# A change to a kernel

A Trainium2 kernel in raw Bass. Each change is traced through the code before it is run; then its result is given, and at the end why.

## The reference

~~~python
import numpy as np
import jax
import jax.numpy as jnp
def _softmax(x, axis=-1):
    return jax.nn.softmax(x, axis=axis)
def _gelu(x):
    return jax.nn.gelu(x, approximate=True)
def _silu(x):
    return jax.nn.silu(x)
def _sigmoid(x):
    return jax.nn.sigmoid(x)
def _layernorm(x, axis=-1, eps=1e-05):
    m = jnp.mean(x, axis=axis, keepdims=True)
    v = jnp.var(x, axis=axis, keepdims=True)
    return (x - m) / jnp.sqrt(v + eps)
def _scatter_add(tgt, idx, src, axis=0):
    return tgt.at[idx].add(src)
def _segment_sum(src, seg, n):
    return jax.ops.segment_sum(src, seg, n)
kernel_name = 'mk_macaron_d1_jaxref_r4_7e7b45'
def setup_inputs(seed: int=0):
    np.random.seed(seed)
    _w = jnp.asarray
    def _L0_attn_setup():
        import jax, jax.numpy as jnp
        import numpy as np
        DT = 0.01
        DAMP_MIN = 0.0005
        BATCH, SEQ, D_IN, N_STATE = (16, 512, 256, 128)
        key = jax.random.key(seed)
        k1, k2, k3, k4, k5 = jax.random.split(key, 5)
        u = jax.random.normal(k1, (BATCH, SEQ, D_IN), jnp.float32)
        A_real = jnp.minimum(jax.random.normal(k2, (N_STATE,), jnp.float32) * 0.1 - DAMP_MIN, -DAMP_MIN)
        A_imag = jax.random.normal(k3, (N_STATE,), jnp.float32)
        B = jax.random.normal(k4, (N_STATE, D_IN), jnp.float32) * 0.02
        C = jax.random.normal(k5, (D_IN, N_STATE), jnp.float32) * 0.02
        return {'u': u, 'A_real': A_real, 'A_imag': A_imag, 'B': B, 'C': C}
    _L0_attn_in = _L0_attn_setup()
    def _L0_ffn_setup():
        import jax, jax.numpy as jnp
        import numpy as np
        B, S, D, E, F = (2, 512, 256, 8, 1024)
        key = jax.random.key(seed)
        ks = jax.random.split(key, 4)
        return {'hidden_states': jax.random.normal(ks[0], (B, S, D), dtype=jnp.float32), 'Wr': jax.random.normal(ks[1], (D, E), dtype=jnp.float32) * (1.0 / np.sqrt(D)), 'W1': jax.random.normal(ks[2], (E, D, F), dtype=jnp.float32) * (1.0 / np.sqrt(D)), 'b1': jnp.zeros((E, F), dtype=jnp.float32), 'W2': jax.random.normal(ks[3], (E, F, D), dtype=jnp.float32) * (1.0 / np.sqrt(F)), 'b2': jnp.zeros((E, D), dtype=jnp.float32)}
    _L0_ffn_in = _L0_ffn_setup()
    _d = {'L0_attn_u': _L0_attn_in['u'], 'L0_attn_A_real': _L0_attn_in['A_real'], 'L0_attn_A_imag': _L0_attn_in['A_imag'], 'L0_attn_B': _L0_attn_in['B'], 'L0_attn_C': _L0_attn_in['C'], 'L0_ffn_Wr': _L0_ffn_in['Wr'], 'L0_ffn_W1': _L0_ffn_in['W1'], 'L0_ffn_b1': _L0_ffn_in['b1'], 'L0_ffn_W2': _L0_ffn_in['W2'], 'L0_ffn_b2': _L0_ffn_in['b2']}
    _x0 = _d['L0_attn_u']
    _d['L0_attn_u'] = jax.random.normal(jax.random.fold_in(jax.random.key(seed), 1), (1, 4096, 256), dtype=_x0.dtype)
    del _x0
    return _d
def reference(L0_attn_u, L0_attn_A_real, L0_attn_A_imag, L0_attn_B, L0_attn_C, L0_ffn_Wr, L0_ffn_W1, L0_ffn_b1, L0_ffn_W2, L0_ffn_b2):
    def _L0_attn_ref(u, A_real, A_imag, B, C):
        import jax, jax.numpy as jnp
        import numpy as np
        DT = 0.01
        DAMP_MIN = 0.0005
        BATCH, SEQ, D_IN, N_STATE = (16, 512, 256, 128)
        dt = jnp.float32(DT)
        a = (A_real + 1j * A_imag).astype(jnp.complex64)
        denom = 1.0 - dt / 2 * a
        a_disc = (1.0 + dt / 2 * a) / denom
        B_disc = jnp.sqrt(dt) * B.astype(jnp.complex64) / denom[:, None]
        Bu = jnp.einsum('btd,nd->tbn', u, B_disc)
        def step(h, bu_t):
            h = a_disc * h + bu_t
            return (h, h)
        h0 = jnp.zeros((u.shape[0], a.shape[0]), jnp.complex64)
        _, hs = jax.lax.scan(step, h0, Bu)
        y = jnp.einsum('tbn,dn->btd', hs.real, C)
        return y
    def _L0_ffn_ref(hidden_states, Wr, W1, b1, W2, b2):
        import jax, jax.numpy as jnp
        import numpy as np
        B, S, D, E, F = (2, 512, 256, 8, 1024)
        b, s, d = hidden_states.shape
        e = Wr.shape[1]
        x = hidden_states.reshape(b * s, d)
        router_logits = x @ Wr
        router_probs = jax.nn.softmax(router_logits, axis=-1)
        expert_idx = jnp.argmax(router_probs, axis=-1)
        p_max = jnp.max(router_probs, axis=-1, keepdims=True)
        def expert_mlp(w1, bb1, w2, bb2):
            h = jax.nn.gelu(x @ w1 + bb1, approximate=False)
            return h @ w2 + bb2
        outs = jax.vmap(expert_mlp)(W1, b1, W2, b2)
        onehot = jax.nn.one_hot(expert_idx, e, dtype=x.dtype)
        next_states = jnp.einsum('te,etd->td', onehot, outs)
        out = p_max * next_states
        return out.reshape(b, s, d)
    x = L0_attn_u
    x = x + 0.5 * _L0_ffn_ref(_layernorm(x, axis=-1), L0_ffn_Wr, L0_ffn_W1, L0_ffn_b1, L0_ffn_W2, L0_ffn_b2)
    x = x + _L0_attn_ref(_layernorm(x, axis=-1), L0_attn_A_real, L0_attn_A_imag, L0_attn_B, L0_attn_C)
    x = x + 0.5 * _L0_ffn_ref(_layernorm(x, axis=-1), L0_ffn_Wr, L0_ffn_W1, L0_ffn_b1, L0_ffn_W2, L0_ffn_b2)
    return x
_drawn_inputs = setup_inputs
def setup_inputs(seed=0):
    import zlib
    import numpy as np
    out = dict(_drawn_inputs(seed))
    spreads = {'L0_ffn_b1': (0.0, 0.279), 'L0_ffn_b2': (0.0, 0.1)}
    factors = {}
    for name, (base, spread) in spreads.items():
        noise = np.random.default_rng([zlib.crc32(name.encode()), seed]).standard_normal(out[name].shape)
        drawn = base * np.exp(spread * noise) if base else spread * noise
        out[name] = jnp.asarray(drawn.astype(out[name].dtype))
    for name, factor in factors.items():
        out[name] = (out[name] * factor).astype(out[name].dtype)
    return out
~~~

## The kernel

This version passes the check below. Parts that the changes do not touch are left out, as marked.

~~~python
from contextlib import ExitStack
import concourse.bass as bass
from concourse import mybir
F32 = mybir.dt.float32
F16 = mybir.dt.float16
BF16 = mybir.dt.bfloat16
I32 = mybir.dt.int32
U32 = mybir.dt.uint32
U8 = mybir.dt.uint8
ALU = mybir.AluOpType
ACT = mybir.ActivationFunctionType
AX = mybir.AxisListType.X
ABSMAX = bass.bass_isa.ReduceOp.absmax
P = 128
T = 4096
D = 256
DC = D // P
E = 8
F = 1024
FC = F // P
N = 128
NJ = T // P
CH = 512
CT = CH // P
NC = T // CH
NT = NJ + E - 1
NTE = NT + NT % 2
XS = 6
XW = D + 8
YW = D + E + 1
GR = 8
RING = 6
EPS = 1e-5
DT = 0.01
BIG = 8192.0
HALF = T / 2.0
SX = 2.0 ** 10
TOP = 2.0 ** 14
HB = float(D)
EXPONENT = 0x7F800000
TINY = 1e-30
WE = DC * F
WB = 2 * WE * 2
LAG = 4
NW = 2 * E
OGR = 4
WARM = 42
KEEP = 16
class Chain:
    def __init__(self, engine, sem):
        self.engine, self.sem, self.n = engine, sem, 0
    def link(self, instruction):
        instruction.then_inc(self.sem, 1)
        self.n += 1
        self.engine.wait_ge(self.sem, self.n)
def macaron(nc, A):
    u, out = A["L0_attn_u"][0], A["out"][0]
    x1_dram = nc.dram_tensor("x_after_ffn1", [T, XW], F32, kind="Internal").ap()
    rec_dram = {ph: nc.dram_tensor(f"records_{ph}", [T, 4], F32, kind="Internal").ap() for ph in (1, 2)}
    x2_dram = nc.dram_tensor("x_after_ssm", [T, D], F32, kind="Internal").ap()
    ctx = ExitStack()
    with ctx:
        def sb(name, shape, dt=F32):
            return ctx.enter_context(nc.sbuf_tensor(name, shape, dt))
        def sem(name):
            return ctx.enter_context(nc.semaphore(name))
        ARENA = 15872
        big = sb("weights_arena", [P, 2 * E * WB + 4 * ARENA], U8)
        iota_r = sb("iota_r", [P, P])
        part = sb("part", [P, 1])
        part_i = sb("part_i", [P, 1], I32)
        iota_i = sb("iota_i", [P, P], I32)
        ident = sb("ident", [P, P])
        upto = sb("upto", [P, P], BF16)
        mark = sb("mark", [P, P], BF16)
        ones = sb("ones", [P, P], BF16)
        one = sb("one", [P, 1])
# ... lines 78 to 96 left out
        wmag = bound[:, 0:NW]
        wscale = sb("wscale", [P, NW])
        gtop = sb("gtop", [P, 1])
        gall = sb("gall", [P, NW + E])
        xscale = sb("xscale", [P, E])
# ... lines 102 to 118 left out
        eid = sb("eid", [P, NT], I32)
        def view(at, *shape, dt=F32):
            size = 1
            for s in shape:
                size *= s
            words = size // 2 if dt in (F16, BF16) else size
            assert at + words <= ARENA
            a = big[:, 2 * E * WB + 4 * at:2 * E * WB + 4 * (at + words)].bitcast(dt)
            names = "abcd"[:len(shape)]
            if len(shape) == 1:
                return a
            return a.rearrange("p (" + " ".join(names) + ") -> p " + " ".join(names),
                               **{n: s for n, s in zip(names, shape)})
        xall = view(0, NC, CT, D)
        xt = [view(8192 + k * DC * CH, DC, CH) for k in range(2)]
# ... lines 134 to 147 left out
        og = [view(6144 + k * XW, XW) for k in range(OGR)]
        xg = [view(8192 + k * D, D) for k in range(RING)]
        xng = [view(9728 + k * D, D) for k in range(2)]
        xts = [view(10240 + k * 256, 2, DC, P, dt=F16) for k in range(2)]
        xs = [view(k * CT * XW, CT, XW) for k in range(XS)]
        uns = [view(6336 + k * CT * D, CT, D) for k in range(2)]
        uts = [view(8384 + k * DC * CH, DC, CH) for k in range(2)]
# ... lines 155 to 161 left out
        psum = ctx.enter_context(nc.psum_tensor("banks", [P, 8, 512], F32))
        bank = [psum[:, k, :] for k in range(8)]
# ... lines 164 to 167 left out
        iota_done = sem("iota_done")
# ... lines 169 to 204 left out
        S = {}
        for ph in (1, 2):
            S[ph] = {k: sem(f"{k}_{ph}") for k in (
                "diff exps onehot counts rec_ready rec_stored pos row rowused sorted_sb owned b2in xn turned "
                "xt_hi xt m1 gelu h_hi hsplit m2 o_chain o").split()}
            S[ph]["gath"] = [sem(f"gath{k}_{ph}") for k in range(RING)]
            S[ph]["scat"] = [sem(f"scat{k}_{ph}") for k in range(RING)]
        sx0 = [sem(f"s_load0_{i}") for i in range(CT)]
        sx = [sem(f"s_load{k}") for k in range(XS)]
        s_store = [sem(f"s_store{k}") for k in range(XS)]
        s_un, s_ut, s_uts, s_g, s_in, s_hr, s_y, s_x2 = (
# ... lines 216 to 219 left out
        x1_chunks = x1_dram.rearrange("(p n i) d -> n p i d", p=P, i=CT)
        x2_chunks = x2_dram.rearrange("(p n i) d -> n p i d", p=P, i=CT)
        def in_slot(k):
            return len(range(k, NT, RING))
        def loads(n):
            return n // XS + (n % XS > 0)
        def weight_parts(e, which):
            a = big[:, (2 * e + which) * WB:(2 * e + which + 1) * WB].bitcast(F16)
            if which == 0:
                a = a.rearrange("p (h w) -> p h w", h=2)
            else:
                a = a.rearrange("p (f h d) -> p h f d", f=FC, h=2)
            return a[:, 0], a[:, 1]
        def raw(e, which):
            a = big[:, (2 * e + which + LAG) * WB:(2 * e + which + LAG + 1) * WB].bitcast(F32)
            return a if which == 0 else a.rearrange("p (f d) -> p f d", f=FC)
        namef = view(15104, 2, 2, NJ)
        braw = view(14336, D)
        craw = view(14592, DC, N)
        b1raw = view(14848, P)[0:E * FC]
        araw = sb("araw", [P, 2])
        NPAR = 6
        block = ctx.enter_context(nc.Block())
        @block.sync
        def _(sp):
            def load_x(c):
                sp.dma_start(xall[:, c], u_chunks[c]).then_inc(xload[c], 16)
            load_x(0)
            sp.dma_start(wr[:], A["L0_ffn_Wr"].rearrange("(c p) e -> p c e", p=P)).then_inc(par_in, 16)
            sp.dma_start(araw[:, 0:1], A["L0_attn_A_real"].unsqueeze(1)).then_inc(par_in, 16)
            sp.dma_start(araw[:, 1:2], A["L0_attn_A_imag"].unsqueeze(1)).then_inc(par_in, 16)
            sp.dma_start(braw, A["L0_attn_B"]).then_inc(par_in, 16)
            sp.dma_start(craw, A["L0_attn_C"].rearrange("(c p) n -> p c n", p=P)).then_inc(par_in, 16)
            sp.dma_start(b1raw, A["L0_ffn_b1"].rearrange("e (c p) -> (e c) p", p=P)).then_inc(par_in, 16)
            for c in (1, 2):
                load_x(c)
            for e in range(E):
                for c in {1: (3, 4, 5), 2: (6, 7)}.get(e, ()):
                    load_x(c)
                if e >= E - 2:
                    sp.wait_ge(a_t, (e - E + 3) * NC // 2)
                    sp.wait_ge(a_stats, (e - E + 3) * NC // 2)
                for which, W in enumerate((W1, W2)):
                    at = (2 * e + which + LAG) * WB
                    sp.dma_start(big[:, at:at + WB].bitcast(F32).rearrange("p (c f) -> p c f", c=W.shape[2]), W[e]) \
                        .then_inc(wload[2 * e + which], 16)
            def load_b2(ph):
                sp.wait_ge(S[ph]["sorted_sb"], 2)
                if ph == 1:
                    sp.wait_ge(w_lo, 2 * (E - 2) + 2)
                else:
                    for k in range(XS):
                        sp.wait_ge(s_store[k], 16 * len(range(k, NC, XS)))
                sp.dma_start(b2b, A["L0_ffn_b2"].rearrange("e d -> (e d)").partition_broadcast(P)) \
                    .then_inc(S[ph]["b2in"], 16)
            def store_records(ph):
                sp.wait_ge(S[ph]["rec_ready"], 1)
                sp.dma_start(rec_dram[ph].rearrange("(p j) k -> p j k", p=P), records[:]).then_inc(S[ph]["rec_stored"], 16)
            store_records(1)
            load_b2(1)
            for k in range(RING):
                sp.wait_ge(S[1]["scat"][k], 16 * in_slot(k))
            for i in range(CT):
                sp.dma_start(xs[0][:, i, :], x1_chunks[0][:, i, :]).then_inc(sx0[i], 16)
            for i in range(CT):
                sp.wait_ge(sx0[i], 16)
            for c in range(1, XS):
                sp.dma_start(xs[c], x1_chunks[c]).then_inc(sx[c], 16)
            for c in range(NC):
                sp.wait_ge(s_x2, c + 1)
                sp.dma_start(x2_chunks[c], xs[c % XS][:, :, 0:D]).then_inc(s_store[c % XS], 16)
                new = c + XS
                if new < NC:
                    sp.wait_ge(s_store[new % XS], 16 * (new // XS))
                    sp.wait_ge(s_sq, c * CT + CT)
                    sp.dma_start(xs[new % XS], x1_chunks[new]).then_inc(sx[new % XS], 16)
            store_records(2)
            load_b2(2)
            for k in range(RING):
                sp.wait_ge(S[2]["scat"][k], 16 * in_slot(k))
        @block.gpsimd
        def _(pool):
            chain = Chain(pool, pool_chain)
            pool.iota(iota_i[:], [[1, P]], base=0, channel_multiplier=0).then_inc(iota_done, 1)
            pool.iota(part_i[:], [[0, 1]], base=0, channel_multiplier=1).then_inc(iota_done, 1)
            pool.memset(mhalf[:], -0.5).then_inc(iota_done, 1)
            pool.wait_ge(iota_done, 3)
            pool.wait_ge(rho_in, 1)
            pool.tensor_tensor(ev[:, 13:14], ev[:, 12:13], mhalf[:, 0:1], ALU.pow).then_inc(rho_out, 1)
            pool.wait_ge(a_ve, 1)
            chain.link(pool.tensor_tensor(rstd, xve, mhalf[:], ALU.pow))
            pool.tensor_tensor(shift, xneg, rstd, ALU.mult).then_inc(a_nb, 1)
            def ffn(ph, src, dst):
                s = S[ph]
                table = src
                pool.wait_ge(s["sorted_sb"], 1)
                if ph == 2:
                    for k in range(XS):
                        pool.wait_ge(s_store[k], 16 * len(range(k, NC, XS)))
                def fetch(q):
                    k = q % RING
                    if q >= RING:
                        pool.wait_ge(s["o"], q - RING + 1)
                    for to, source, index in ((xg[k], table, 0), (recf[:, k, :], rec_dram[ph], 2 - ph)):
                        if q == 0 and to is not xg[0]:
                            pool.wait_ge(s["sorted_sb"], 2)
                            pool.wait_ge(s["rec_stored"], 16)
                        pool.indirect_dma_start(to, None, source, bass.IndirectOffsetOnAxis(
                            ap=sorti[:, q, index:index + 1].bitcast(U32), axis=0)).then_inc(s["gath"][k], 16)
                def scatter(q):
                    pool.wait_ge(s["o"], q + 1)
                    o = og[q % OGR] if ph == 1 else og[q % OGR][:, 0:D]
                    if ph == 1:
                        pool.wait_ge(o_stat, q + 1)
                    pool.indirect_dma_start(dst, bass.IndirectOffsetOnAxis(ap=sorti[:, q, 2:3].bitcast(U32), axis=0),
                                            o, None, bounds_check=T - 1, oob_is_err=False) \
                        .then_inc(s["scat"][q % RING], 16)
                for q in range(RING):
                    fetch(q)
                for q in range(NT):
                    scatter(q)
                    if q + RING < NT:
                        fetch(q + RING)
            ffn(1, u, x1_dram)
            for c in range(NC):
                pool.wait_ge(s_ve, c + 1)
                pool.tensor_tensor(rstd[:, c * CT:(c + 1) * CT], ve1[:], mhalf[:, 0:CT], ALU.pow).then_inc(s_pow, 1)
            for some in (slice(0, (NC - 2) * CT), slice((NC - 2) * CT, NJ)):
                pool.wait_ge(s_sq, some.stop)
                chain.link(pool.tensor_scalar(ve2[:, some], ssq[:, some], 1.0 / D, EPS, ALU.mult, ALU.add))
                chain.link(pool.tensor_tensor(rstd[:, some], ve2[:, some], mhalf[:, some], ALU.pow))
                pool.tensor_tensor(shift[:, some], nm2[:, some], rstd[:, some], ALU.mult).then_inc(s_rstd, 1)
            ffn(2, x2_dram, out)
        @block.scalar
        def _(act):
            def turned_x(c):
                act.wait_ge(a_t, c + 1)
                if c >= 2:
                    act.wait_ge(a_lg, c - 1)
                for d in range(DC):
                    last = act.copy(xt[c % 2][:, d, :], bank[2 * (c % 2) + d][:])
                last.then_inc(a_xt, 1)
            def row_sums(e, which):
                act.wait_ge(wload[2 * e + which], 16)
                src = raw(e, which)
                to = dump if which == 0 else dump.rearrange("p (f d) -> p f d", f=FC)
                n = 2 * e + which
                if n:
                    act.wait_ge(w_sum, n)
                act.activation(to, src, ACT.Abs, accum_out=wsum[:, n:n + 1]).then_inc(w_sum, 1)
            def high_part(e, which):
                hi, lo = weight_parts(e, which)
                n = 2 * e + which
                act.wait_ge(w_sc, e + 1)
                if e >= 2:
                    act.wait_ge(w_lo, n - LAG + 1)
                act.activation(hi, raw(e, which), ACT.Copy, scale=wscale[:, n:n + 1]).then_inc(w_hi, 1)
            def odds(ph):
                act.wait_ge(S[ph]["diff"], 1)
                act.activation(rts[ph][:, E * NJ:2 * E * NJ], rts[ph][:, 0:E * NJ], ACT.Exp).then_inc(S[ph]["exps"], 1)
# ... lines 380 to 405 left out
            def ffn(ph):
                s = S[ph]
                act.activation(spare[:], mhalf[:, 0:1], ACT.Gelu)
                act.wait_ge(s["owned"], 1)
                act.wait_ge(inv_done, 1)
                def norm(q):
                    if q >= 2:
                        act.wait_ge(s["turned"], q - 1)
                    act.wait_ge(s["gath"][q % RING], q // RING * 32 + 32)
                    act.activation(xng[q % 2], xg[q % RING], ACT.Identity, bias=recf[:, q % RING, 0:1],
                                   scale=recf[:, q % RING, 1:2]).then_inc(s["xn"], 1)
                experts = {}
                def high_x(q):
                    e = experts[q] = act.value_load(eid[0:1, q:q + 1], min_val=0, max_val=E - 1)
                    act.wait_ge(s["turned"], q + 1)
                    if q >= 2:
                        act.wait_ge(s["m1"], q * 2 - 2)
                    act.activation(xts[q % 2][:, 0], bank[6 + q % 2][:, 0:DC * P].rearrange("p (c t) -> p c t", c=DC), ACT.Copy,
                                   scale=xscale[:, bass.ds(e, 1)]).then_inc(s["xt_hi"], 1)
                norm(0)
                norm(1)
                high_x(0)
                for q in range(NT):
                    if q + 2 < NT:
                        norm(q + 2)
                    if q + 1 < NT:
                        high_x(q + 1)
                    e = experts[q]
                    for half in range(2):
                        act.wait_ge(s["m1"], q * 2 + half + 1)
                        if half == 0 and q >= 2:
                            act.wait_ge(s["hsplit"], q * 2 - 2)
                        for f in range(half * 4, half * 4 + 4):
                            src = bank[2 * (q % 2) + half][:, (f % 4) * P:(f % 4 + 1) * P]
                            last = act.activation(hb[q % 2][:, f, :], src, ACT.Gelu,
                                                  bias=b1t[:, bass.ds(e * FC + f, 1)], scale=inv1[:, bass.ds(e, 1)])
                        last.then_inc(s["gelu"], 1)
            ffn(1)
            act.activation(spare[:], mhalf[:, 0:1], ACT.Exp)
            for c in range(-2, NC + 1):
# ... lines 446 to 454 left out
                if n < NC:
# ... lines 456 to 459 left out
                    for i in range(CT):
                        j = n * CT + i
                        act.activation(uns[n % 2][:, i, :], x[:, i, 0:D], ACT.Identity, bias=shift[:, j:j + 1],
                                       scale=rstd[:, j:j + 1]).then_inc(s_un, 1)
                b = c - 1
                if 0 <= b < NC:
# ... lines 466 to 476 left out
        def _(dve):
            chain = Chain(dve, dve_chain)
            link = chain.link
            dve.wait_ge(iota_done, 2)
            dve.tensor_copy(iota_r[:], iota_i[:])
            link(dve.tensor_copy(part[:], part_i[:]))
            dve.memset(onesf, 1.0)
            dve.tensor_scalar(ident[:], iota_r[:], part[:], None, ALU.is_equal).then_inc(const_done, 1)
            dve.tensor_scalar(upto[:], iota_r[:], part[:], -1.0, ALU.is_le, ALU.mult)
            dve.tensor_scalar(mark[:], iota_r[:], part[:], BIG, ALU.is_equal, ALU.mult)
            dve.memset(ones[:], 1.0)
            dve.memset(one[:], 1.0)
            dve.tensor_scalar(rev[:], iota_r[:, 0:E], -1.0, float(E), ALU.mult, ALU.add)
            dve.tensor_scalar(tiles_at[:], iota_r[:, 0:NTE], float(P), BIG, ALU.mult, ALU.add)
# ... lines 491 to 499 left out
            def entry_stats(c):
                dve.wait_ge(xload[c], 16)
                for i in range(CT):
                    last = dve.bn_stats(xstat[:, c * CT + i, :], xall[:, c, i, :])
                last.then_inc(a_stats, 1)
                dve.wait_ge(a_stats, c + 1)
                for i in range(CT):
                    last = dve.bn_aggr(xmv[:, c * CT + i, :], xstat[:, c * CT + i, :])
                return last
            def weight_scales(e):
                two = slice(2 * e, 2 * e + 2)
                dve.wait_ge(w_sum, 2 * e + 2)
                link(dve.tensor_scalar(wsum[:, two], wsum[:, two], TINY, 1.0 / TOP, ALU.max, ALU.mult))
                link(dve.tensor_scalar(wmag[:, two].bitcast(I32), wsum[:, two].bitcast(I32), EXPONENT, None,
                                       ALU.bitwise_and))
                dve.reciprocal(wscale[:, two], wmag[:, two]).then_inc(w_sc, 1)
            def low_part(e, which):
                hi, lo = weight_parts(e, which)
                n = 2 * e + which
                dve.wait_ge(w_hi, n + 1)
                dve.scalar_tensor_tensor(lo, raw(e, which), wscale[:, n:n + 1], hi, ALU.mult, ALU.subtract) \
                    .then_inc(w_lo, 1)
# ... lines 522 to 556 left out
            def double(n):
                c0, s0 = turn[:, 0, 0:n], turn[:, 1, 0:n]
                cn, sn = turn[:, 0, n - 1:n], turn[:, 1, n - 1:n]
                dve.tensor_scalar(back[:, 0, 0:n], s0, sn, None, ALU.mult)
                link(dve.tensor_scalar(back[:, 1, 0:n], c0, sn, None, ALU.mult))
                dve.scalar_tensor_tensor(turn[:, 0, n:2 * n], c0, cn, back[:, 0, 0:n], ALU.mult, ALU.subtract)
                link(dve.scalar_tensor_tensor(turn[:, 1, n:2 * n], s0, cn, back[:, 1, 0:n], ALU.mult, ALU.add))
            def readout(part):
                col_a, col_b, how = (0, 1, ALU.subtract) if part == 0 else (1, 0, ALU.add)
                tmp = angle[:, part, :]
                link(dve.tensor_scalar(tmp, turn[:, col_b, :], col(15), None, ALU.mult))
                link(dve.scalar_tensor_tensor(back[:, part, :], turn[:, col_a, :], col(14), tmp, ALU.mult, how))
            def bounds_up():
                dve.wait_ge(g_t, 1)
                link(dve.tensor_reduce(gtop[0:NW + E, :], bank[7][0:NW + E, 0:P], AX, ALU.max))
                dve.tensor_scalar(gbc[0:NW + E, :], onesf[0:NW + E, :], gtop[0:NW + E, :], None, ALU.mult) \
                    .then_inc(g_max, 1)
            def product_scales():
# ... lines 575 to 579 left out
                link(dve.tensor_scalar(hpow[:].bitcast(I32), hpow[:].bitcast(I32), EXPONENT, None, ALU.bitwise_and))
                link(dve.scalar_tensor_tensor(inv2[:], of(gall, 1), 1.0 / TOP, hpow[:], ALU.mult, ALU.mult))
                link(dve.reciprocal(gall[:], gall[:]))
                link(dve.scalar_tensor_tensor(xscale[:], of(wmag, 0), SX, of(gall, 0), ALU.mult, ALU.mult))
                dve.scalar_tensor_tensor(hscale[:], of(wmag, 1), TOP, of(gall, 1), ALU.mult, ALU.mult)
                link(dve.reciprocal(hpow[:], hpow[:]))
                dve.tensor_tensor(hscale[:], hscale[:], hpow[:], ALU.mult).then_inc(inv_done, 1)
# ... lines 587 to 590 left out
            def places(ph):
                at = rts[ph]
                return (*(at[:, E * NJ * k:E * NJ * (k + 1)] for k in range(3)), at[:, 768:896].bitcast(BF16), at[:, 896:1153],
                        *(at[:, 1160 + NJ * k:1160 + NJ * (k + 1)] for k in range(3)),
                        *(at[:, 1256 + E * k:1256 + E * (k + 1)] for k in range(5)),
                        *(at[:, 1296 + NJ * k:1296 + NJ * (k + 1)].bitcast(F16).rearrange("p (j k) -> p j k", k=2)
                          for k in range(2)))
# ... lines 598 to 611 left out
            def route_odds(ph):
                diff = placed[ph][0]
                dve.wait_ge(a_nb if ph == 1 else s_rstd, ph)
                dve.tensor_tensor(je(diff), je(diff), over_e(rstd), ALU.mult).then_inc(S[ph]["diff"], 1)
# ... lines 616 to 637 left out
            def pairs(a, n, m):
                return a.unsqueeze(2).to_broadcast([P, n, m // 2, 2])
            def all_pairs(a, n):
                return a.rearrange("p (m k) -> p m k", k=2).unsqueeze(1).to_broadcast([P, n, a.shape[1] // 2, 2])
            def route_tiles(ph):
                s = S[ph]
                pos, slot2, tile2 = placed[ph][7], placed[ph][13], placed[ph][14]
                posi, sloti = placed[ph][5].bitcast(I32), placed[ph][6].bitcast(I32)
                both = lambda a: a.unsqueeze(2).to_broadcast([P, NJ, 2])
                link(dve.tensor_copy(posi, pos))
                link(dve.tensor_scalar(sloti, posi, P - 1, None, ALU.bitwise_and))
                dve.tensor_copy(slot2, both(sloti))
                link(dve.tensor_tensor(tile2, both(pos), both(sloti), ALU.subtract))
                by_pair = lambda a: a.rearrange("p j (m k) -> p j m k", k=2)
                link(dve.tensor_tensor(by_pair(q1), all_pairs(tiles_at[:], NJ), pairs(tile2, NJ, NTE), ALU.is_equal))
                dve.tensor_tensor(by_pair(sval), by_pair(q1), pairs(names[:, ph - 1], NJ, NTE), ALU.mult).then_inc(s["pos"], 1)
            def route_rows(ph, g):
                slot2 = placed[ph][13]
                rows = slice(GR * g, GR * g + GR)
                dve.tensor_tensor(onerow[:, rows, :].rearrange("p j (m k) -> p j m k", k=2), all_pairs(slots[:], GR),
                                  pairs(slot2[:, rows], GR, P), ALU.is_equal).then_inc(S[ph]["row"], 1)
            def route_owners(ph):
                ends = placed[ph][10]
                ntc = view(12288, NT, E)
                link(dve.scalar_tensor_tensor(ntc, iota_r[:, 0:NT].unsqueeze(2).to_broadcast([P, NT, E]), float(P),
                                              ends.unsqueeze(1).to_broadcast([P, NT, E]), ALU.mult, ALU.is_ge))
                eidf = view(12800, NT)
                link(dve.tensor_reduce(eidf, ntc, AX, ALU.add))
                dve.tensor_scalar(eid[:], eidf, float(E - 1), None, ALU.min).then_inc(S[ph]["owned"], 1)
            def route_weigh(ph):
                s = S[ph]
                exps = placed[ph][1]
                dve.wait_ge(s["exps"], 1)
                link(dve.tensor_reduce(halfp, je(exps), AX, ALU.add))
                link(dve.reciprocal(halfp, halfp))
                dve.tensor_scalar(halfp, halfp, 0.5, None, ALU.mult).then_inc(s["rec_ready"], 1)
            def route_sorted(ph):
                s = S[ph]
# ... lines 676 to 678 left out
                link(dve.tensor_scalar(above, name, 0.0, None, ALU.is_gt))
                dve.scalar_tensor_tensor(sorti[:, :, 0], name, HALF, above, ALU.add, ALU.subtract).then_inc(s["sorted_sb"], 1)
                dve.tensor_scalar(empty, name, 0.0, BIG, ALU.is_equal, ALU.mult)
                dve.wait_ge(s["sorted_sb"], 1)
# ... lines 683 to 687 left out
            def ffn(ph):
                s = S[ph]
                dve.wait_ge(s["sorted_sb"], 2)
                dve.wait_ge(s["owned"], 1)
                experts = {}
                def split_x(q):
                    e = experts[q] = dve.value_load(eid[0:1, q:q + 1], min_val=0, max_val=E - 1)
                    src = bank[6 + q % 2][:, 0:DC * P].rearrange("p (c t) -> p c t", c=DC)
                    sc = xscale[:, bass.ds(e, 1)]
                    dve.wait_ge(s["xt_hi"], q + 1)
                    dve.scalar_tensor_tensor(xts[q % 2][:, 1], src, sc, xts[q % 2][:, 0], ALU.mult, ALU.subtract) \
                        .then_inc(s["xt"], 1)
                def split_h(q):
                    sc = hscale[:, bass.ds(experts[q], 1)]
                    if q >= 2:
                        dve.wait_ge(s["m2"], q - 1)
                    for half in range(2):
                        f = slice(4 * half, 4 * half + 4)
                        dve.wait_ge(s["gelu"], q * 2 + half + 1)
                        dve.tensor_scalar(hs[q % 2][:, 0, f, :], hb[q % 2][:, f, :], sc, None, ALU.mult) \
                            .then_inc(s["h_hi"], 1)
                        dve.wait_ge(s["h_hi"], q * 2 + half + 1)
                        dve.scalar_tensor_tensor(hs[q % 2][:, 1, f, :], hb[q % 2][:, f, :], sc,
                                                 hs[q % 2][:, 0, f, :], ALU.mult, ALU.subtract).then_inc(s["hsplit"], 1)
                def result(q):
                    e = experts[q]
                    if q == 0:
                        dve.wait_ge(s["b2in"], 16)
                    dve.wait_ge(s["m2"], q + 1)
                    if q >= OGR:
                        dve.wait_ge(s["scat"][(q - OGR) % RING], (q - OGR) // RING * 16 + 16)
                    o, acc = og[q % OGR], bank[4 + q % 2]
                    i2 = inv2[:, bass.ds(e, 1)]
                    dve.scalar_tensor_tensor(o[:, 0:D], acc[:, 0:D], i2, b2b[:, bass.ds(e * D, D)], ALU.mult, ALU.add) \
                        .then_inc(s["o_chain"], 1)
                    dve.wait_ge(s["o_chain"], q + 1)
                    dve.scalar_tensor_tensor(o[:, 0:D], o[:, 0:D], recf[:, q % RING, 2:3], xg[q % RING], ALU.mult, ALU.add) \
                        .then_inc(s["o"], 1)
                    if ph == 1:
                        dve.wait_ge(s["o"], q + 1)
                        dve.bn_stats(o[:, D:D + 6], o[:, 0:D]).then_inc(o_stat, 1)
                split_x(0)
                split_x(1)
                split_h(0)
                for q in range(NT):
                    if q + 2 < NT:
                        split_x(q + 2)
                    if q + 1 < NT:
                        split_h(q + 1)
                    result(q)
                    if ph == 1:
                        if 8 <= q < 17:
                            double(1 << (q - 8))
# ... lines 741 to 797 left out
            ffn(1)
            def first_moments(n):
                tokens = slice(n * CT, (n + 1) * CT)
                if n == 0:
                    for i in range(CT):
                        dve.wait_ge(sx0[i], 16)
                else:
                    dve.wait_ge(sx[n % XS], 16 * loads(n))
                for i in range(CT):
                    last = dve.bn_aggr(mv1[:, n * CT + i, :], xs[n % XS][:, i, D:D + 6])
                last.then_inc(s_mv, 1)
                dve.wait_ge(s_mv, n + 1)
                if n >= 1:
                    dve.wait_ge(s_pow, n)
                dve.tensor_scalar(ve1[:], mv1[:, tokens, 1], EPS, None, ALU.add).then_inc(s_ve, 1)
            def first_scales(n):
                tokens = slice(n * CT, (n + 1) * CT)
                dve.wait_ge(s_pow, n + 1)
                dve.scalar_tensor_tensor(shift[:, tokens], mv1[:, tokens, 0], -1.0, rstd[:, tokens], ALU.mult, ALU.mult) \
                    .then_inc(s_nb, 1)
                dve.wait_ge(s_ve, n + 1)
                dve.tensor_tensor(std1[:, tokens], ve1[:], rstd[:, tokens], ALU.mult).then_inc(s_std, 1)
            first_moments(0)
            first_scales(0)
            for i in range(CT):
                dve.wait_ge(s_ut, i + 1)
                dve.tensor_copy(uts[0][:, :, i * P:(i + 1) * P], bank[4 + i][:, 0:DC * P].rearrange("p (c t) -> p c t", c=DC)) \
                    .then_inc(s_uts, 1)
            first_moments(1)
            for c in range(NC + 1):
                if c < NC:
                    m, z = mod[c % 2], zz[c % 2]
                    dve.wait_ge(s_g, c + 1)
                    dve.tensor_tensor(m, bank[2].unsqueeze(1).to_broadcast([P, 2, CH]), turn[:], ALU.mult).then_inc(s_in, 1)
                    if c == 0:
                        first_scales(1)
                    dve.wait_ge(s_in, c + 1)
                    dve.tensor_tensor_scan(z[:, 0, :], rho[:].to_broadcast([P, CH]), m[:, 0, :], state[:, 0:1],
                                           ALU.mult, ALU.add).then_inc(s_zr, 1)
# ... lines 837 to 886 left out
        def _(pe):
# ... lines 888 to 896 left out
            def turn_rows(src, banks, done):
                for d in range(DC):
                    for i in range(CT):
                        last = pe.transpose(banks[d][:, i * P:(i + 1) * P], src[:, i, d * P:(d + 1) * P], ident[:])
                last.then_inc(done, 1)
            def route_logits(src, by, dst, done):
                for i in range(CT):
                    for d in range(DC):
                        last = pe.matmul(dst[:, i * E:(i + 1) * E], src[:, d, i * P:(i + 1) * P], by[:, d, :],
                                         start=(d == 0), stop=(d == DC - 1))
                last.then_inc(done, 1)
            def entry_turn(c):
                pe.wait_ge(xload[c], 16)
                if c >= 2:
                    pe.wait_ge(a_xt, c - 1)
                turn_rows(xall[:, c], bank[2 * (c % 2):2 * (c % 2) + 2], a_t)
# ... lines 913 to 924 left out
            def largest_bounds():
                pe.wait_ge(g_in, 1)
                pe.transpose(bank[7][0:NW + E, 0:P], bound[:], ident[:]).then_inc(g_t, 1)
                pe.wait_ge(g_max, 1)
                pe.matmul(bank[7][:, 256:256 + NW + E], gbc[0:NW + E, :], ident[0:NW + E, 0:NW + E], start=True,
                          stop=True).then_inc(g_all, 1)
# ... lines 931 to 951 left out
            def ffn(ph):
                s = S[ph]
                def turn_tile(q):
                    pe.wait_ge(s["xn"], q + 1)
                    if q >= 2:
                        pe.wait_ge(s["xt"], q - 1)
                    for d in range(DC):
                        last = pe.transpose(bank[6 + q % 2][:, d * P:(d + 1) * P], xng[q % 2][:, d * P:(d + 1) * P],
                                            ident[:])
                    last.then_inc(s["turned"], 1)
                def weights_of(q):
                    return pe.snap(pe.value_load(eid[0:1, q:q + 1], min_val=0, max_val=E - 1) * (2 * WB))
                def product1(q, w):
                    pe.wait_ge(s["xt"], q + 1)
                    for half in range(2):
                        acc = bank[2 * (q % 2) + half]
                        if q >= 2:
                            pe.wait_ge(s["gelu"], q * 2 - 3 + half)
                        blocks = [[big[:, bass.ds(w + 2 * (wpart * WE + d * F + f * P), 2 * P)].bitcast(F16)
                                   for wpart in range(2) for d in range(DC)] for f in range(4 * half, 4 * half + 4)]
                        for block_of in blocks[0] + blocks[1] + blocks[2] + blocks[3]:
                            pe.lower_ap(block_of, for_matmul_weights=True)
                        for f, weights in enumerate(blocks):
                            n = 0
                            for wpart in range(2):
                                for d in range(DC):
                                    for xpart in range(2 - wpart):
                                        last = pe.matmul(acc[:, f * P:(f + 1) * P], weights[wpart * DC + d],
                                                         xts[q % 2][:, xpart, d, :], start=(n == 0), stop=(n == 5))
                                        n += 1
                        last.then_inc(s["m1"], 1)
                def product2(q, w):
                    acc = bank[4 + q % 2][:, 0:D]
# ... lines 985 to 1060 left out
INPUTS = ("L0_attn_u L0_attn_A_real L0_attn_A_imag L0_attn_B L0_attn_C L0_ffn_Wr L0_ffn_W1 L0_ffn_b1 L0_ffn_W2 "
          "L0_ffn_b2").split()
def kernel(**inputs):
    import concourse.bacc as bacc
    import numpy as np
    from concourse.bass_utils import run_bass_kernel_spmd
    nc = bacc.Bacc("TRN2", target_bir_lowering=False, num_devices=1)
    arrays = {name: np.ascontiguousarray(inputs[name]) for name in INPUTS}
    aps = {name: nc.dram_tensor(name, a.shape, F32, kind="ExternalInput").ap() for name, a in arrays.items()}
    aps["out"] = nc.dram_tensor("out", (1, T, D), F32, kind="ExternalOutput").ap()
    macaron(nc, aps)
    return run_bass_kernel_spmd(nc, [arrays], core_ids=[0]).results[0]["out"]
~~~

## The check

Each version is built for the chip and then run in the instruction-level simulator with its race detector on. The run must end, and the outputs must be finite and agree with the reference within bounds. A version can fail by a data race, a semaphore race, a deadlock, NaN or inf, wrong values, a read of memory that it has not written, or a refusal by the build. The simulator fills memory that was never written with NaN and refuses most reads of bytes that still belong to an earlier tile.

## Change 1, to the kernel above

~~~diff
--- before.py
+++ after.py
@@ -69,8 +69,8 @@
         iota_r = sb("iota_r", [P, P])
         part = sb("part", [P, 1])
         part_i = sb("part_i", [P, 1], I32)
-        iota_i = sb("iota_i", [P, P], I32)
         ident = sb("ident", [P, P])
+        ident_h = sb("ident_h", [P, P], F16)
         upto = sb("upto", [P, P], BF16)
         mark = sb("mark", [P, P], BF16)
         ones = sb("ones", [P, P], BF16)
@@ -148,6 +148,7 @@
         og = [view(6144 + k * XW, XW) for k in range(OGR)]
         xg = [view(8192 + k * D, D) for k in range(RING)]
         xng = [view(9728 + k * D, D) for k in range(2)]
+        halves = [view(10752 + k * D, 2, D, dt=F16) for k in range(2)]
         xts = [view(10240 + k * 256, 2, DC, P, dt=F16) for k in range(2)]
         xs = [view(k * CT * XW, CT, XW) for k in range(XS)]
         uns = [view(6336 + k * CT * D, CT, D) for k in range(2)]
@@ -206,10 +207,9 @@
         for ph in (1, 2):
             S[ph] = {k: sem(f"{k}_{ph}") for k in (
                 "diff exps onehot counts rec_ready rec_stored pos row rowused sorted_sb owned b2in xn turned "
-                "xt_hi xt m1 gelu h_hi hsplit m2 o_chain o").split()}
+                "rows xt m1 gelu h_hi hsplit m2 o_chain o").split()}
             S[ph]["gath"] = [sem(f"gath{k}_{ph}") for k in range(RING)]
             S[ph]["scat"] = [sem(f"scat{k}_{ph}") for k in range(RING)]
-        sx0 = [sem(f"s_load0_{i}") for i in range(CT)]
         sx = [sem(f"s_load{k}") for k in range(XS)]
         s_store = [sem(f"s_store{k}") for k in range(XS)]
         s_un, s_ut, s_uts, s_g, s_in, s_hr, s_y, s_x2 = (
@@ -221,8 +221,10 @@
         x2_chunks = x2_dram.rearrange("(p n i) d -> n p i d", p=P, i=CT)
         def in_slot(k):
             return len(range(k, NT, RING))
+        def turned_x(q):
+            return bank[6 + q % 2][:, 0:D].bitcast(F16).rearrange("p (h c t) -> p h c t", h=2, c=DC)
         def loads(n):
-            return n // XS + (n % XS > 0)
+            return n // XS + 1
         def weight_parts(e, which):
             a = big[:, (2 * e + which) * WB:(2 * e + which + 1) * WB].bitcast(F16)
             if which == 0:
@@ -234,6 +236,7 @@
             a = big[:, (2 * e + which + LAG) * WB:(2 * e + which + LAG + 1) * WB].bitcast(F32)
             return a if which == 0 else a.rearrange("p (f d) -> p f d", f=FC)
         namef = view(15104, 2, 2, NJ)
+        iota_i = view(15232, P, dt=I32)
         braw = view(14336, D)
         craw = view(14592, DC, N)
         b1raw = view(14848, P)[0:E * FC]
@@ -279,11 +282,10 @@
             load_b2(1)
             for k in range(RING):
                 sp.wait_ge(S[1]["scat"][k], 16 * in_slot(k))
-            for i in range(CT):
-                sp.dma_start(xs[0][:, i, :], x1_chunks[0][:, i, :]).then_inc(sx0[i], 16)
-            for i in range(CT):
-                sp.wait_ge(sx0[i], 16)
-            for c in range(1, XS):
+            for c in (0, 1):
+                sp.dma_start(xs[c], x1_chunks[c]).then_inc(sx[c], 16)
+            sp.wait_ge(sx[1], 16)
+            for c in range(2, XS):
                 sp.dma_start(xs[c], x1_chunks[c]).then_inc(sx[c], 16)
             for c in range(NC):
                 sp.wait_ge(s_x2, c + 1)
@@ -300,7 +302,7 @@
         @block.gpsimd
         def _(pool):
             chain = Chain(pool, pool_chain)
-            pool.iota(iota_i[:], [[1, P]], base=0, channel_multiplier=0).then_inc(iota_done, 1)
+            pool.iota(iota_i, [[1, P]], base=0, channel_multiplier=0).then_inc(iota_done, 1)
             pool.iota(part_i[:], [[0, 1]], base=0, channel_multiplier=1).then_inc(iota_done, 1)
             pool.memset(mhalf[:], -0.5).then_inc(iota_done, 1)
             pool.wait_ge(iota_done, 3)
@@ -410,27 +412,22 @@
                 act.wait_ge(inv_done, 1)
                 def norm(q):
                     if q >= 2:
-                        act.wait_ge(s["turned"], q - 1)
+                        act.wait_ge(s["rows"], q - 1)
                     act.wait_ge(s["gath"][q % RING], q // RING * 32 + 32)
                     act.activation(xng[q % 2], xg[q % RING], ACT.Identity, bias=recf[:, q % RING, 0:1],
                                    scale=recf[:, q % RING, 1:2]).then_inc(s["xn"], 1)
-                experts = {}
                 def high_x(q):
-                    e = experts[q] = act.value_load(eid[0:1, q:q + 1], min_val=0, max_val=E - 1)
-                    act.wait_ge(s["turned"], q + 1)
+                    norm(q)
                     if q >= 2:
-                        act.wait_ge(s["m1"], q * 2 - 2)
-                    act.activation(xts[q % 2][:, 0], bank[6 + q % 2][:, 0:DC * P].rearrange("p (c t) -> p c t", c=DC), ACT.Copy,
-                                   scale=xscale[:, bass.ds(e, 1)]).then_inc(s["xt_hi"], 1)
-                norm(0)
-                norm(1)
-                high_x(0)
+                        act.wait_ge(s["turned"], q - 1)
+                    act.wait_ge(s["xn"], 2 * q + 1)
+                    act.activation(halves[q % 2][:, 0, :], xng[q % 2], ACT.Copy, scale=SX).then_inc(s["xn"], 1)
+                for q in range(3):
+                    high_x(q)
                 for q in range(NT):
-                    if q + 2 < NT:
-                        norm(q + 2)
-                    if q + 1 < NT:
-                        high_x(q + 1)
-                    e = experts[q]
+                    if q + 3 < NT:
+                        high_x(q + 3)
+                    e = act.value_load(eid[0:1, q:q + 1], min_val=0, max_val=E - 1)
                     for half in range(2):
                         act.wait_ge(s["m1"], q * 2 + half + 1)
                         if half == 0 and q >= 2:
@@ -478,12 +475,13 @@
             chain = Chain(dve, dve_chain)
             link = chain.link
             dve.wait_ge(iota_done, 2)
-            dve.tensor_copy(iota_r[:], iota_i[:])
+            dve.tensor_copy(iota_r[:], iota_i)
             link(dve.tensor_copy(part[:], part_i[:]))
             dve.memset(onesf, 1.0)
             dve.tensor_scalar(ident[:], iota_r[:], part[:], None, ALU.is_equal).then_inc(const_done, 1)
             dve.tensor_scalar(upto[:], iota_r[:], part[:], -1.0, ALU.is_le, ALU.mult)
             dve.tensor_scalar(mark[:], iota_r[:], part[:], BIG, ALU.is_equal, ALU.mult)
+            dve.tensor_scalar(ident_h[:], iota_r[:], part[:], None, ALU.is_equal)
             dve.memset(ones[:], 1.0)
             dve.memset(one[:], 1.0)
             dve.tensor_scalar(rev[:], iota_r[:, 0:E], -1.0, float(E), ALU.mult, ALU.add)
@@ -580,7 +578,7 @@
                 link(dve.tensor_scalar(hpow[:].bitcast(I32), hpow[:].bitcast(I32), EXPONENT, None, ALU.bitwise_and))
                 link(dve.scalar_tensor_tensor(inv2[:], of(gall, 1), 1.0 / TOP, hpow[:], ALU.mult, ALU.mult))
                 link(dve.reciprocal(gall[:], gall[:]))
-                link(dve.scalar_tensor_tensor(xscale[:], of(wmag, 0), SX, of(gall, 0), ALU.mult, ALU.mult))
+                link(dve.scalar_tensor_tensor(xscale[:], of(wmag, 0), 1.0, of(gall, 0), ALU.mult, ALU.mult))
                 dve.scalar_tensor_tensor(hscale[:], of(wmag, 1), TOP, of(gall, 1), ALU.mult, ALU.mult)
                 link(dve.reciprocal(hpow[:], hpow[:]))
                 dve.tensor_tensor(hscale[:], hscale[:], hpow[:], ALU.mult).then_inc(inv_done, 1)
@@ -690,13 +688,16 @@
                 dve.wait_ge(s["sorted_sb"], 2)
                 dve.wait_ge(s["owned"], 1)
                 experts = {}
-                def split_x(q):
+                def split_rows(q):
+                    dve.wait_ge(s["xn"], 2 * q + 2)
+                    dve.scalar_tensor_tensor(halves[q % 2][:, 1, :], xng[q % 2], SX, halves[q % 2][:, 0, :], ALU.mult,
+                                             ALU.subtract).then_inc(s["rows"], 1)
+                def copy_x(q):
                     e = experts[q] = dve.value_load(eid[0:1, q:q + 1], min_val=0, max_val=E - 1)
-                    src = bank[6 + q % 2][:, 0:DC * P].rearrange("p (c t) -> p c t", c=DC)
-                    sc = xscale[:, bass.ds(e, 1)]
-                    dve.wait_ge(s["xt_hi"], q + 1)
-                    dve.scalar_tensor_tensor(xts[q % 2][:, 1], src, sc, xts[q % 2][:, 0], ALU.mult, ALU.subtract) \
-                        .then_inc(s["xt"], 1)
+                    dve.wait_ge(s["turned"], q + 1)
+                    if q >= 2:
+                        dve.wait_ge(s["m1"], q * 2 - 2)
+                    dve.tensor_scalar(xts[q % 2], turned_x(q), xscale[:, bass.ds(e, 1)], None, ALU.mult).then_inc(s["xt"], 1)
                 def split_h(q):
                     sc = hscale[:, bass.ds(experts[q], 1)]
                     if q >= 2:
@@ -726,14 +727,19 @@
                     if ph == 1:
                         dve.wait_ge(s["o"], q + 1)
                         dve.bn_stats(o[:, D:D + 6], o[:, 0:D]).then_inc(o_stat, 1)
-                split_x(0)
-                split_x(1)
+                split_rows(0)
+                split_rows(1)
+                copy_x(0)
+                copy_x(1)
+                split_rows(2)
                 split_h(0)
                 for q in range(NT):
                     if q + 2 < NT:
-                        split_x(q + 2)
+                        copy_x(q + 2)
                     if q + 1 < NT:
                         split_h(q + 1)
+                    if q + 3 < NT:
+                        split_rows(q + 3)
                     result(q)
                     if ph == 1:
                         if 8 <= q < 17:
@@ -798,11 +804,7 @@
             ffn(1)
             def first_moments(n):
                 tokens = slice(n * CT, (n + 1) * CT)
-                if n == 0:
-                    for i in range(CT):
-                        dve.wait_ge(sx0[i], 16)
-                else:
-                    dve.wait_ge(sx[n % XS], 16 * loads(n))
+                dve.wait_ge(sx[n % XS], 16 * loads(n))
                 for i in range(CT):
                     last = dve.bn_aggr(mv1[:, n * CT + i, :], xs[n % XS][:, i, D:D + 6])
                 last.then_inc(s_mv, 1)
@@ -819,18 +821,17 @@
                 dve.tensor_tensor(std1[:, tokens], ve1[:], rstd[:, tokens], ALU.mult).then_inc(s_std, 1)
             first_moments(0)
             first_scales(0)
+            first_moments(1)
+            first_scales(1)
             for i in range(CT):
                 dve.wait_ge(s_ut, i + 1)
                 dve.tensor_copy(uts[0][:, :, i * P:(i + 1) * P], bank[4 + i][:, 0:DC * P].rearrange("p (c t) -> p c t", c=DC)) \
                     .then_inc(s_uts, 1)
-            first_moments(1)
             for c in range(NC + 1):
                 if c < NC:
                     m, z = mod[c % 2], zz[c % 2]
                     dve.wait_ge(s_g, c + 1)
                     dve.tensor_tensor(m, bank[2].unsqueeze(1).to_broadcast([P, 2, CH]), turn[:], ALU.mult).then_inc(s_in, 1)
-                    if c == 0:
-                        first_scales(1)
                     dve.wait_ge(s_in, c + 1)
                     dve.tensor_tensor_scan(z[:, 0, :], rho[:].to_broadcast([P, CH]), m[:, 0, :], state[:, 0:1],
                                            ALU.mult, ALU.add).then_inc(s_zr, 1)
@@ -952,12 +953,12 @@
             def ffn(ph):
                 s = S[ph]
                 def turn_tile(q):
-                    pe.wait_ge(s["xn"], q + 1)
+                    pe.wait_ge(s["rows"], q + 1)
                     if q >= 2:
                         pe.wait_ge(s["xt"], q - 1)
-                    for d in range(DC):
-                        last = pe.transpose(bank[6 + q % 2][:, d * P:(d + 1) * P], xng[q % 2][:, d * P:(d + 1) * P],
-                                            ident[:])
+                    for half in range(2):
+                        for d in range(DC):
+                            last = pe.transpose(turned_x(q)[:, half, d, :], halves[q % 2][:, half, d * P:(d + 1) * P], ident_h[:])
                     last.then_inc(s["turned"], 1)
                 def weights_of(q):
                     return pe.snap(pe.value_load(eid[0:1, q:q + 1], min_val=0, max_val=E - 1) * (2 * WB))
~~~

### Trace

1. The hunks, in order.
- `iota_i` leaves `sb`; `ident_h` [P, P] F16 is added.
- `halves[k]` are arena views at word 10752 + 256k, shape (2, D) F16.
- Semaphore `xt_hi` becomes `rows`; `sx0` is removed.
- `turned_x(q)` is an F16 view of bank 6 + q%2; `loads(n)` becomes n//6 + 1.
- `iota_i` becomes an arena view at word 15232.
- SP loads `xs[0]` whole on `sx[0]`, then waits `sx[1]`.
- Pool iota writes the view.
- ACT: `norm` waits `rows`; `high_x` writes `halves[:,0]` and increments `xn` a second time; lookahead 3.
- DVE reads the view and writes `ident_h`.
- `xscale` loses the factor SX.
- DVE: `split_rows` and `copy_x` replace `split_x`; new loop order.
- `first_moments` waits `sx`; moments and scales of chunk 1 move ahead of the `uts` copies.
- PE `turn_tile` waits `rows` and transposes fp16 with `ident_h`.

2. Arena addresses. `halves` covers words 10752 to 11264, directly after `xts` (10240 to 10752). Other views in lines 134 to 161, such as `hb` and `hs`, are left out, so an overlap cannot be checked. `iota_i` covers words 15232 to 15360, after `namef` (15104 + 128 = 15232) and below ARENA 15872. Raw weights end at byte (15 + 4 + 1) * 8192 = 163840, arena word (163840 - 131072)/4 = 8192, so neither new view is touched by them. SBUF use falls by 256 bytes per partition.

3. `iota_i`: Pool writes it with `then_inc(iota_done, 1)`; DVE has `dve.wait_ge(iota_done, 2)` before the copy, and the first two increments come from the two iotas. Written before read. `ident_h` reads `iota_r` and `part` after `link(...)`. It carries no increment, but PE first reads it after `rows` >= 1, a later DVE increment, with many linked self-waits in between, so the write has finished.

4. Are the operands legal? `turned_x` is 256 fp32 words, 512 fp16, split h=2, c=2, t=128. The Trainium skill, "PSUM — Partial Sum Buffer", says transposes write the input dtype uncast, and that a 2-byte transpose lands correctly when each run has unit step, even length and a 4-byte aligned start. The runs are 128 elements at multiples of 256 bytes. It also warns that such a transpose clears the bank's written bits, but nothing printed accumulates in banks 6 and 7 during `ffn`. DVE reads PSUM as fp16 with one PSUM input and writes SBUF: legal. `copy_x` shapes are [P, 2, 2, 128] on both sides.

5. Counts of `xn`. Each `high_x(q)` increments twice, so `norm(q)` brings it to 2q+1 and the copy to 2q+2. For q=0: ACT waits 1, DVE waits 2. For q=38 (NT = 39): 77 and 78. These match, and the same-engine read of `xng` is closed by `act.wait_ge(s["xn"], 2 * q + 1)`.

6. Reuse of `xng[q%2]`. Readers of tile q-2 are the ACT copy and `split_rows(q-2)`. `act.wait_ge(s["rows"], q - 1)` covers the second, which itself waited `xn` >= 2q-2 for the first.

7. Reuse of `halves[q%2]`. The high write waits `turned` >= q-1, the last transpose of tile q-2. The Trainium skill, "TensorE: Matmul & The Clock Gate", says matmuls end in program order, so all four transposes are done. The DVE read of the high half in `split_rows(q-2)` is covered through `rows`. The low write follows `xn` >= 2q+2 and inherits the same wait.

8. Bank 6 + q%2 and `xts`. PE waits `xt` >= q-1, the read by `copy_x(q-2)`. `copy_x(q)` waits `turned` >= q+1, and `m1` >= 2q-2, the end of `product1(q-2)`, before overwriting `xts`. The `m1` wait that left ACT has thus moved to the new writer. ACT no longer reads these banks.

9. Does the deeper lookahead close a cycle? The PE loop that calls `turn_tile`, `product1` and `product2` is left out and unchanged, so its order is not guessed; only its data needs are used.
- Prologue: `high_x(2)` needs `rows` >= 1 and `turned` >= 1, from `split_rows(0)` and `turn_tile(0)`. `copy_x(1)` needs `turn_tile(1)`, as `split_x(1)` already did through `xt_hi`. `split_rows(2)` needs `high_x(2)`. `split_h(0)` needs gelu(0), which on ACT now follows `high_x(3)`, needing `rows` >= 2 and `turned` >= 2. Both are met.
- ACT trip q: `high_x(q+3)` needs `split_rows(q+1)` (DVE trip q-2), `turn_tile(q+1)`, and gather q+3. For q+3 >= 6 the gather needs `o` >= q-2, which is `result(q-3)`, plus `scatter(q-3)`. At q=10: `result(7)` lies in DVE trip 7, which needs gelu(8), done in ACT trip 8.
- DVE trip q: `copy_x(q+2)` needs `turn_tile(q+2)` before `split_h(q+1)` and `result(q)`. In the passing code `split_x(q+2)` needed the same turn, and gelu(q) besides. `turn_tile(q+2)` now needs `split_rows(q+2)`, in DVE trip q-1 after `split_h(q)`.
- That last need is new: PE stalls for ever only if `turn_tile(q+2)` precedes `product1(q)`, since `split_h(q)` needs gelu(q). The old `turn_tile(q+2)` needed `norm(q+2)` and `xt` >= q+1, neither of which needs `product1(q)`, so the printed waits do not exclude that order. At q=0 `split_rows(2)` stands before `split_h(0)` and passes. At q=1, `turn_tile(3)` needs `split_rows(3)`, after `split_h(1)`, after gelu(1), after `product1(1)`. Whether PE issues `turn_tile(3)` before `product1(1)` is decided in the omitted lines. This remains open.
- Last trips: `high_x` and `split_rows` reach 38 at q=35, `copy_x` at q=36.

10. Loads of `xs`. NC = 8, XS = 6. `loads(0)` = 1, `loads(6)` = `loads(7)` = 2. `sx[0]` reaches 16 at the first load and 32 at chunk 6. That reload is issued after `s_store[0]` >= 16, long after the first landed, so one DMA per semaphore is in flight. The old `loads(6)` = 1 reflected `sx0`; other uses of `sx0` in omitted lines would have appeared in the diff. ACT readers come behind the DVE scales, in lines left out.

11. Moved `first_moments(1)` and `first_scales(1)`. The write of `ve1` waits `s_pow` >= 1 for Pool's read. Is it ordered after the read of `ve1` by the `std1` instruction of `first_scales(0)`? The wait `s_mv` >= 2 is on a later DVE instruction, which closes it. `s_pow` >= 2 needs only `s_ve` = 2, with no dependence on `s_ut`. No cycle. `s_nb` and `s_std` keep their order.

12. Values. High is fp16(1024·xn), with |xn| < 16, so below 16384 and finite. `xscale` is now a ratio of the expert's `wmag` to `gall`; `wmag` is a power of two and `gall` comes from `largest_bounds`, a maximum, so the ratio appears to be a power of two at most 1, exact apart from subnormals in the low half. The total factor SX·ratio is unchanged, so `inv1` still fits. Part of `product_scales` is left out.

13. Forecast. No printed line shows a certain fault. The open points are the PE order in step 9, which would give a deadlock, and an unseen overlap of `halves`. The riskiest new access is the overwrite of `halves[q%2]` against the transposes of tile q-2, closed by `act.wait_ge(s["turned"], q - 1)`. A pass is expected.

Verdict before the run: it passes the check (chance of passing: 66 in 100).

### Result

The version passed the check.

## Why change 1 passed

A near version produced NaN or inf:

~~~text
NonfiniteError: weights_arena has 15558 nonfinite elements, 94.95849609375%
~~~

From that version to this one (the hunks that bear on the fault; 6 others are left out):

~~~diff
--- before.py
+++ after.py
@@ -581,5 +579,5 @@
                 link(dve.scalar_tensor_tensor(inv2[:], of(gall, 1), 1.0 / TOP, hpow[:], ALU.mult, ALU.mult))
                 link(dve.reciprocal(gall[:], gall[:]))
-                link(dve.scalar_tensor_tensor(xscale[:], of(wmag, 0), SX, of(gall, 0), ALU.mult, ALU.mult))
+                link(dve.scalar_tensor_tensor(xscale[:], of(wmag, 0), 1.0, of(gall, 0), ALU.mult, ALU.mult))
                 dve.scalar_tensor_tensor(hscale[:], of(wmag, 1), TOP, of(gall, 1), ALU.mult, ALU.mult)
                 link(dve.reciprocal(hpow[:], hpow[:]))
~~~

The change moves the factor `SX` = 1024 ahead of the transpose. ACT writes `halves[q % 2][:, 0, :]` with `scale=SX`, and `split_rows` also uses `SX`. `copy_x` then multiplies by `xscale` into the fp16 `xts`, so `SX` must leave `xscale`. The line that keeps it right is `scalar_tensor_tensor(xscale[:], of(wmag, 0), 1.0, of(gall, 0), ...)`.

The rule comes from the code: the factor is applied once. A row normalised over 256 values has |xn| < 16, so 1024·xn stays below 16384, inside the fp16 maximum of 65504. The earlier passing kernel also had `SX` in that line, but there the transposed rows were unscaled fp32, so it acted once.

The near version kept `SX` in both places, giving 2^20·xn times the ratio of `wmag` to `gall`. The message fits this. 15558 at 94.958% means 16384 = 128 × 128 elements, the size of the matmul operand `xts[q % 2][:, xpart, d, :]`, a view of `weights_arena`. With ratio 1, overflow starts near |xn| = 1/16, which about 95% of normal values exceed. The message does not name the operand, and the weight blocks and the transposed slices of `halves` are views of the same size, so the high half of `xts` is identified by the 95% count, not by name. That one-line difference alone was not run, and no chip run is shown.

The trace in hindsight. Step 12 decided it: "The total factor SX·ratio is unchanged". Its bound of 1 on the ratio rested on left-out lines of `product_scales`. Step 13 ranked the `halves` overwrite as riskiest, while the near run failed on the scale.

Step 9 is false in "only if `turn_tile(q+2)` precedes `product1(q)`". `split_rows(q+2)` follows `split_h(q)`, which also waits `m2` >= q-1, so a turn issued ahead of `product2(q-2)` would stall too.

Steps 2, 9 and 10 rested on left-out lines. In the simulator the pass settles both open doubts: the PE order gives no deadlock, and no harmful overlap of `halves` appeared.

To carry over. When a scale factor moves to an earlier stage of a path that ends in fp16, multiply all the factors from source to final write. Confirm that each is applied once and that the largest input stays below 65504.
